# A change to a kernel

A Trainium2 kernel in Tile. Each change is traced through the code before it is run; then its result is given, and at the end why.

## The inputs

From the reference program:

~~~python
kernel_name = 'mk_adj_preln_d4_adj_64_1af81e'
~~~

The reference program's inputs, by name, type and shape:

~~~text
x: float32 [4096, 64]
adj: float32 [4096, 4096]
L0_gnn_r: float32 [1]
L0_gnn_w_att: float32 [128, 1]
L0_gnn_b_att: float32 [1]
L1_gnn_W: float32 [128, 64]
L1_gnn_b: float32 [64]
L2_gnn_W: float32 [2, 128, 64]
L3_gnn_weight: float32 [64, 64]
L3_gnn_bias: float32 [64]
~~~

## The kernel

This version passes the check below. Parts that the changes do not touch are left out, as marked.

~~~python
from contextlib import ExitStack
import concourse.bass as bass
import concourse.tile as tile
from concourse import mybir
from concourse._compat import with_exitstack
F32 = mybir.dt.float32
BF16 = mybir.dt.bfloat16
FP8 = mybir.dt.float8e4
I16 = mybir.dt.int16
I32 = mybir.dt.int32
U32 = mybir.dt.uint32
AF = mybir.ActivationFunctionType
ALU = mybir.AluOpType
AX = mybir.AxisListType
P = 128
N = 4096
D = 64
NCH = N // P
QW = 1024
NQ = N // QW
NB = QW // 512
QCH = QW // P
GC = 2
NG = NCH // GC
LN_EPS = 1e-5
MIN_NORM = 1e-15
EPS = 0.004
L2_EPS = 1e-12
T_MAX = 1.0 - 2.0**-23
T_SMALL2 = 1e-12
NOISE2 = 2e-13
RSQRT_MIN = 1e-26
MAX_NEIGH = 100
UNIT = 2.0**7
UNIT_F = 2.0**23
NW = N // 16
NS = 8
GRP = 8
NE = GRP + 1
DQ = D + 1
TW = D + 4
def general(ctx, tc, x_in, adj_t, r_in, w_att, b_att, w1, b1, w2, w3, b3, out):
    nc = tc.nc
    V, S, G, T = nc.vector, nc.scalar, nc.gpsimd, nc.tensor
    keep = ctx.enter_context(tc.tile_pool(name="keep", bufs=1))
    adjp = ctx.enter_context(tc.tile_pool(name="adjp", bufs=3))
    psum = ctx.enter_context(tc.tile_pool(name="psum", bufs=1, space=bass.MemoryType.PSUM))
    def mm_bank(name):
        return psum.tile([P, 512], F32, tag="mm", bufs=4, name=name)
    def acc_banks(q, name):
        return [psum.tile([P, 512], F32, tag=f"acc{NB * (q % 2) + b}", name=f"{name}{q}_{b}") for b in range(NB)]
    def load_adj(q, g, name):
        t = adjp.tile([P, GC, QW], F32, tag="adj", name=f"{name}_adj{q}_{g}")
        nc.sync.dma_start(
            t, adj_t[g * GC * P : (g + 1) * GC * P, q * QW : (q + 1) * QW].rearrange("(c p) i -> p c i", p=P)
        )
        return t
    x = keep.tile([P, NCH, D], F32, name="x")
    nc.sync.dma_start(x, x_in)
    r_t = keep.tile([P, 1], F32, name="r_t")
    nc.scalar.dma_start(r_t, r_in[None, :].to_broadcast([P, 1]))
    batt_t = keep.tile([P, 1], F32, name="batt_t")
    nc.scalar.dma_start(batt_t, b_att[None, :].to_broadcast([P, 1]))
    watt_t = keep.tile([P, 2, D], F32, name="watt_t")
# ... lines 65 to 67 left out
    w1_t = keep.tile([D, 2, D], F32, name="w1_t")
    nc.scalar.dma_start(w1_t, w1.rearrange("(s d) e -> d s e", s=2))
    w2_t = keep.tile([D, 4, D], F32, name="w2_t")
    nc.scalar.dma_start(w2_t, w2.rearrange("k (s d) e -> d (k s) e", s=2))
    w3_t = keep.tile([D, D], F32, name="w3_t")
    nc.scalar.dma_start(w3_t, w3)
    b1_t = keep.tile([P, D], F32, name="b1_t")
    nc.scalar.dma_start(b1_t, b1[None, :].to_broadcast([P, D]))
    b3_t = keep.tile([P, D], F32, name="b3_t")
    nc.scalar.dma_start(b3_t, b3[None, :].to_broadcast([P, D]))
    diff = keep.tile([P, P], F32, name="diff")
    G.iota(diff, pattern=[[1, P]], base=0, channel_multiplier=-1, allow_small_or_imprecise_dtypes=True)
    ident = keep.tile([P, P], F32, name="ident")
    V.tensor_scalar(ident, diff, 0.0, None, op0=ALU.is_equal)
    two_t = keep.tile([P, 1], F32, name="two_t")
    V.memset(two_t, 2.0)
    def over_d(a, n=NCH):
        return a[:, :, None].to_broadcast([P, n, D])
    def along_d(w, n=NCH):
        return w[:, None, :].to_broadcast([P, n, D])
    def sum_d(out_, a):
        V.tensor_reduce(out_, a, AX.X, ALU.add)
    def root(pool, a, n, name):
        s = pool.tile([P, n], F32, tag=f"rt_s{n}", name=f"{name}_s")
        S.activation(s, a, AF.Sqrt)
        inv = pool.tile([P, n], F32, tag=f"rt_i{n}", name=f"{name}_i")
        V.reciprocal(inv, s)
        q = pool.tile([P, n], F32, tag=f"rt_q{n}", name=f"{name}_q")
        V.tensor_mul(q, a, inv)
        V.tensor_add(q, q, s)
        V.tensor_scalar_mul(s, q, 0.5)
        V.reciprocal(inv, s)
        return s, inv
    def layernorm_relu(pool, h, name):
        st = pool.tile([P, NCH], F32, tag="ln_st", name=f"{name}_st")
        cen = pool.tile([P, NCH, D], F32, tag="ln_c", name=f"{name}_c")
        sq = pool.tile([P, NCH, D], F32, tag="ln_sq", name=f"{name}_sq")
# ... lines 105 to 108 left out
        var = pool.tile([P, NCH], F32, tag="ln_v", name=f"{name}_v")
        sum_d(var, sq)
        V.tensor_scalar(var, var, 1.0 / D, LN_EPS, op0=ALU.mult, op1=ALU.add)
        _, inv = root(pool, var, NCH, name)
        V.tensor_mul(cen, cen, over_d(inv))
        V.tensor_scalar_max(h, cen, 0.0)
    def transpose_rows(dst, src, cols, name):
        for m in range(NCH // 4):
            pt = mm_bank(f"{name}_t{m}")
            for k in range(4):
                T.transpose(pt[:cols, k * P : (k + 1) * P], src[:, 4 * m + k, :], ident)
            if m % 2:
                V.tensor_copy(dst[:, m * 512 : (m + 1) * 512], pt[:cols, :])
            else:
                S.copy(dst[:, m * 512 : (m + 1) * 512], pt[:cols, :])
    def adj_product(stat, cols, name, done):
        for q in range(NQ):
            acc = acc_banks(q, name)
# ... lines 127 to 136 left out
    with tc.tile_pool(name="l0", bufs=1) as l0:
        hv = l0.tile([P, NCH, D + 1], F32, name="hv")
        h = hv[:, :, :D]
        rhs = l0.tile([D + 3, N], F32, name="rhs")
        lden = l0.tile([D + 2, N], F32, name="lden")
        ldis = l0.tile([D + 2, N], F32, name="ldis")
        sel = l0.tile([D + 3, P], F32, name="sel")
        V.tensor_copy(sel, ident[: D + 3, D + 2 : D + 3].to_broadcast([D + 3, P]))
        def small(name):
            return l0.tile([P, NCH], F32, name=name)
        def scalar(name):
            return l0.tile([P, 1], F32, name=name)
# ... lines 149 to 156 left out
        V.tensor_scalar(kap_t, c_t, MIN_NORM, T_SMALL2, op0=ALU.mult, op1=ALU.max)
# ... lines 158 to 160 left out
        with tc.tile_pool(name="l0s", bufs=1) as l0s:
            layernorm_relu(l0s, h, "ln0")
            sq = l0s.tile([P, NCH, D], F32, tag="ln_sq", name="sq0")
# ... lines 164 to 169 left out
            pn = l0s.tile([P, NCH], F32, name="pn")
# ... lines 171 to 173 left out
            tcl = l0s.tile([P, NCH], F32, name="tcl")
            V.tensor_scalar_min(tcl, tn, T_MAX)
            y1 = l0s.tile([P, NCH], F32, name="y1")
            V.tensor_scalar_add(y1, tcl, 1.0)
            la = l0s.tile([P, NCH], F32, name="la")
            lb = l0s.tile([P, NCH], F32, name="lb")
# ... lines 180 to 185 left out
            att = l0s.tile([P, NCH], F32, name="att")
            V.tensor_mul(att, la, lb)
            V.tensor_scalar_mul(att, att, 0.5)
            left = l0s.tile([P, NCH], F32, name="left")
# ... lines 190 to 195 left out
            aug = l0s.tile([P, NCH, D + 3], F32, name="aug")
# ... lines 197 to 201 left out
            augl = l0s.tile([P, NCH, D + 2], F32, name="augl")
# ... lines 203 to 209 left out
        vu = l0.tile([P, NCH, D + 1], F32, name="vu")
        def work(tag, name, **kw):
            return l0w.tile([P, GC, QW], F32, tag=tag, name=name, **kw)
# ... lines 213 to 232 left out
        def stage2(q, g, st):
            for c in range(GC):
                gap, y, e, y1 = (st[k][:, c, :] for k in ("gap", "y", "e", "den"))
                V.scalar_tensor_tensor(e, e, -10.0 / 3.0, e, op0=ALU.add, op1=ALU.mult)
                V.scalar_tensor_tensor(y, e, 5.0, y, op0=ALU.add, op1=ALU.mult)
                V.scalar_tensor_tensor(gap, y, 0.375, gap, op0=ALU.mult, op1=ALU.mult)
                V.tensor_scalar_min(gap, gap, T_MAX)
                V.tensor_scalar_add(y1, gap, 1.0)
# ... lines 241 to 263 left out
        def finish(q, acc):
            vt = l0w.tile([D + 1, QW], F32, tag="vt", bufs=1, name=f"vt{q}")
            for b in range(NB):
                S.copy(vt[:, b * 512 : (b + 1) * 512], acc[b][: D + 1, :])
            for m in range(QCH // 4):
                pt = mm_bank(f"vut{q}_{m}").rearrange("p (k d) -> p k d", k=4)
                for k in range(4):
                    col = (4 * m + k) * P
                    T.transpose(pt[:, k, : D + 1], vt[:, col : col + P], ident[: D + 1, : D + 1])
                n = q * QCH + 4 * m
                S.copy(vu[:, n : n + 4, :], pt[:, :, : D + 1])
        steps = [(q, g) for q in range(NQ) for g in range(NG)]
        state, lefts, accs = {}, {}, {}
        with tc.tile_pool(name="l0w", bufs=2) as l0w:
            for k in range(len(steps) + 1):
                if k < len(steps):
                    q, g = steps[k]
                    if g == 0:
                        lefts[q] = l0w.tile([P, QW], F32, tag="left", name=f"left{q}")
# ... lines 283 to 298 left out
        with tc.tile_pool(name="l0e", bufs=1) as l0e:
            def t1(name):
                return l0e.tile([P, NCH], F32, name=name)
            t = l0e.tile([P, NCH, D], F32, name="t_e")
            sup = l0e.tile([P, NCH, D], F32, name="sup")
# ... lines 304 to 346 left out
    lp = ctx.enter_context(tc.tile_pool(name="lp", bufs=2))
    lw = ctx.enter_context(tc.tile_pool(name="lw", bufs=2))
    ls = ctx.enter_context(tc.tile_pool(name="ls", bufs=1))
    ha = lp.tile([P, NCH, D + 1], F32, tag="h", name="h1")
    V.memset(ha[:, :, D : D + 1], 1.0)
    layernorm_relu(ls, ha[:, :, :D], "ln1")
    h_t = lp.tile([D, N], F32, tag="ht", name="h1t")
    transpose_rows(h_t, ha[:, :, :D], D, "h1t")
    one_t = keep.tile([P, 1], F32, name="one_t")
    V.memset(one_t, 1.0)
    def l1_done(q, acc):
        ag = lw.tile([D + 1, QW], F32, tag="ag", name=f"ag1_{q}")
        z = lw.tile([P, QCH, D], F32, tag="z", name=f"z1_{q}")
        dg = lw.tile([P, QCH], F32, tag="dg", name=f"dg{q}")
# ... lines 361 to 384 left out
        sq = lw.tile([P, QCH, D], F32, tag="zsq", name=f"zsq{q}")
        V.tensor_mul(sq, z, z)
        nr = lw.tile([P, QCH], F32, tag="nr", name=f"nr{q}")
        sum_d(nr, sq)
        V.tensor_scalar_max(nr, nr, L2_EPS * L2_EPS)
        _, inr = root(lw, nr, QCH, f"nr{q}")
# ... lines 391 to 394 left out
    cur = lp.tile([P, NCH, D], F32, tag="h", name="h2")
    layernorm_relu(ls, cur, "ln2")
    for hop in range(2):
        cur_t = lp.tile([D, N], F32, tag="ht", name=f"h2t{hop}")
        transpose_rows(cur_t, cur, D, f"h2t{hop}")
        nxt = lp.tile([P, NCH, D], F32, tag="h", name=f"hop{hop}") if hop == 0 else None
        def l2_done(q, acc, hop=hop, cur_t=cur_t, nxt=nxt):
            ag = lw.tile([D + 1, QW], F32, tag="ag", name=f"ag2_{hop}_{q}")
# ... lines 403 to 413 left out
            else:
                z = lw.tile([P, QCH, D], F32, tag="z", name=f"z2_{q}")
# ... lines 416 to 419 left out
    h3 = lp.tile([P, NCH, D], F32, tag="h", name="h3")
    layernorm_relu(ls, h3, "ln3")
    h3_t = lp.tile([D, N], F32, tag="ht", name="h3t")
    transpose_rows(h3_t, h3, D, "h3t")
    supp = lp.tile([P, NCH, D], F32, tag="h", name="supp")
# ... lines 425 to 431 left out
    tri_f = keep.tile([P, P], F32, name="tri_f")
    tri = keep.tile([P, P], BF16, name="tri")
    fill_f = keep.tile([P, P], F32, name="fill_f")
    fill = keep.tile([P, P], BF16, name="fill")
# ... lines 436 to 439 left out
    for q in range(NQ):
        acc = acc_banks(q, "l3")
        cnt = [mm_bank(f"cnt{q}_{b}") for b in range(NB)]
        pend = None
        def product(item):
            n, wt = item
            for b in range(NB):
                T.matmul(
                    acc[b][:D, :], supp[:, n, :], wt[:, b * 512 : (b + 1) * 512],
                    start=(n == NCH - 1), stop=(n == 0),
                )
        for g in reversed(range(NG)):
            a = load_adj(q, g, "l3")
            mask = lw.tile([P, GC, QW], BF16, tag="mask", name=f"mask{q}_{g}")
            V.tensor_scalar(mask, a, 0.0, None, op0=ALU.not_equal)
            for c in reversed(range(GC)):
                n = g * GC + c
                first, last = n == NCH - 1, n == 0
                wt = lw.tile([P, QW], F32, tag="wt", bufs=3, name=f"wt{q}_{n}")
# ... lines 459 to 477 left out
        ot = lw.tile([D + 1, QW], F32, tag="ag", name=f"ot{q}")
# ... lines 479 to 483 left out
        z = lw.tile([P, QCH, D], F32, tag="z", name=f"z3_{q}")
        rows = slice(q * QCH, (q + 1) * QCH)
        V.tensor_add(z, po, x[:, rows, :])
        nc.sync.dma_start(out[:, rows, :], z)
def neighbours(ctx, tc, x_in, x, sh, adj_t, over):
    nc = tc.nc
    V, S, G, T = nc.vector, nc.scalar, nc.gpsimd, nc.tensor
    l0 = ctx.enter_context(tc.tile_pool(name="l0", bufs=1))
    l0w = ctx.enter_context(tc.tile_pool(name="l0w", bufs=2))
    l0e = ctx.enter_context(tc.tile_pool(name="l0e", bufs=1))
    strm = ctx.enter_context(tc.tile_pool(name="strm", bufs=4))
    dram = ctx.enter_context(tc.tile_pool(name="dram", bufs=1, space=bass.MemoryType.DRAM))
    psum = ctx.enter_context(tc.tile_pool(name="psum0", bufs=1, space=bass.MemoryType.PSUM))
    def block(name):
        return l0w.tile([P, 8, D], F32, tag="block", bufs=6, name=name)
    def load(b, v):
        a = strm.tile([P, 4, 512], F32, tag="a", name=f"a0_{b}_{v}")
        nc.sync.dma_start(
            a, adj_t[v * 4 * P : (v + 1) * 4 * P, b * 512 : (b + 1) * 512].rearrange("(c p) i -> p c i", p=P)
        )
        return a
    nc.sync.dma_start(x, x_in)
    pidx = l0.tile([P, 1], I32, name="pidx")
    G.iota(pidx, pattern=[[0, 1]], base=0, channel_multiplier=1)
    p32_f = l0.tile([P, 1], F32, name="p32_f")
    G.iota(p32_f, pattern=[[0, 1]], base=0, channel_multiplier=NCH, allow_small_or_imprecise_dtypes=True)
    io8 = l0.tile([P, 8], F32, name="io8")
    G.iota(io8, pattern=[[1, 8]], base=1, channel_multiplier=0, allow_small_or_imprecise_dtypes=True)
    word_b = l0.tile([1, NCH, 8], BF16, name="word_b")
    G.iota(word_b, pattern=[[1, NCH], [NCH, 8]], base=0, channel_multiplier=0, allow_small_or_imprecise_dtypes=True)
    ones1 = l0.tile([1, P], BF16, name="ones1")
    V.memset(ones1, 1.0)
    noff = l0.tile([P, GRP, 16], F32, name="noff")
# ... lines 517 to 520 left out
    pr_i = l0.tile([P, 1], I32, name="pr_i")
    pc_i = l0.tile([P, 1], I32, name="pc_i")
    pc_f = l0.tile([P, 1], F32, name="pc_f")
    cc = l0.tile([P, 8], F32, name="cc")
    wpack = l0.tile([P, 8], BF16, name="wpack")
    V.tensor_scalar(pr_i, pidx, 15, None, op0=ALU.bitwise_and)
    V.tensor_scalar(pc_i, pidx, 4, None, op0=ALU.logical_shift_right)
    V.tensor_scalar_add(pc_f, pc_i, 1.0)
    V.tensor_scalar(cc, io8, pc_f, None, op0=ALU.is_equal)
    V.tensor_scalar(pr_i, pr_i, 127 + 8, None, op0=ALU.add)
    V.tensor_scalar(pr_i, pr_i, 23, None, op0=ALU.logical_shift_left)
    V.tensor_scalar_mul(wpack, cc, pr_i.bitcast(F32))
    def scalar(name):
        return l0.tile([P, 1], F32, name=name)
# ... lines 535 to 543 left out
    V.tensor_scalar(kap_t, c_t, MIN_NORM, T_SMALL2, op0=ALU.mult, op1=ALU.max)
    rc_t, irc_t = sh.root(l0, c_t, 1, "rc")
    def bc(a, n):
        return a[:, :, None].to_broadcast([P, a.shape[1], n])
    def inv_root(a, n, name):
        y = l0e.tile([P, n], F32, tag=f"ir_y{n}", name=f"{name}_y")
        e = l0e.tile([P, n], F32, tag=f"ir_e{n}", name=f"{name}_e")
        S.activation(y, a, AF.Abs_reciprocal_sqrt)
        yield 0.1
        V.tensor_mul(e, y, y)
        yield 0.2
        V.tensor_mul(e, e, a)
        yield 0.2
        V.scalar_tensor_tensor(e, e, -10.0 / 3.0, e, op0=ALU.add, op1=ALU.mult)
        yield 0.2
        V.scalar_tensor_tensor(y, e, 5.0, y, op0=ALU.add, op1=ALU.mult)
        yield 0.2
        V.tensor_scalar_mul(y, y, 0.375)
        yield 0.2
        return y
    def drain(gen):
        try:
            while True:
                next(gen)
        except StopIteration as end:
            return end.value
    tab = l0.tile([P, NCH, TW], F32, name="tab")
    h = tab[:, :, :D]
    x2 = l0.tile([P, NCH], F32, name="x2")
    left = l0.tile([P, NCH], F32, name="left")
    beta = l0.tile([P, NCH], F32, name="beta")
    clipb = l0.tile([P, NCH], F32, name="clipb")
    rows_d = dram.tile([N + 1, TW], F32, name="rows_d")
    none = l0.tile([1, TW], F32, name="none")
    V.memset(none, 0.0)
    nc.scalar.dma_start(rows_d[0:1, :], none)
    def row(name):
        return l0.tile([P, NCH], F32, name=name)
    def rows_of(m):
        return slice(8 * m, 8 * m + 8)
    def row_stage():
        st, var, right = row("st"), row("var"), row("right")
        cens = []
        for m in range(NQ):
            V.tensor_reduce(st[:, rows_of(m)], x[:, rows_of(m), :], AX.X, ALU.add)
            V.tensor_scalar_mul(st[:, rows_of(m)], st[:, rows_of(m)], 1.0 / D)
            cen, sq = l0w.tile([P, 8, D], F32, tag="cen", bufs=4, name=f"cen{m}"), block(f"sq{m}")
            V.tensor_sub(cen, x[:, rows_of(m), :], bc(st[:, rows_of(m)], D))
            S.activation(sq, cen, AF.Square)
            V.tensor_reduce(var[:, rows_of(m)], sq, AX.X, ALU.add)
            cens.append(cen)
        V.tensor_scalar(var, var, 1.0 / D, LN_EPS, op0=ALU.mult, op1=ALU.add)
        _, inv = sh.root(l0, var, NCH, "ln0")
        for m in range(NQ):
            V.tensor_mul(cens[m], cens[m], bc(inv[:, rows_of(m)], D))
            S.activation(h[:, rows_of(m), :], cens[m], AF.Relu)
            sq, sr = block(f"sqx{m}"), block(f"sqr{m}")
            S.activation(sq, h[:, rows_of(m), :], AF.Square)
            G.tensor_mul(sr, h[:, rows_of(m), :], sh.wr_t[:, None, :].to_broadcast([P, 8, D]))
            V.tensor_reduce(x2[:, rows_of(m)], sq, AX.X, ALU.add)
            V.tensor_reduce(right[:, rows_of(m)], sr, AX.X, ALU.add)
        pn, tcl, y1, la, lb = row("pn"), row("tcl"), row("y1"), row("la"), row("lb")
        V.tensor_scalar_max(pn, x2, MIN_NORM)
        iv = drain(inv_root(pn, NCH, "att"))
        V.tensor_mul(tcl, pn, iv)
        V.tensor_scalar(tcl, tcl, rc_t, T_MAX, op0=ALU.mult, op1=ALU.min)
        V.tensor_scalar_add(y1, tcl, 1.0)
        S.activation(la, y1, AF.Ln)
        S.activation(lb, y1, AF.Ln, scale=-1.0, bias=two_t)
        V.tensor_scalar(iv, iv, irc_t, 0.5, op0=ALU.mult, op1=ALU.mult)
        V.scalar_tensor_tensor(tcl, y1, -1.0, tcl, op0=ALU.add, op1=ALU.subtract)
        V.tensor_copy(tab[:, :, D + 1], x2)
        V.tensor_scalar(tab[:, :, D], x2, c_t, 1.0, op0=ALU.mult, op1=ALU.add)
        V.tensor_scalar_mul(pn, x2, c_t)
        V.tensor_scalar(tab[:, :, D + 3], pn, NOISE2, RSQRT_MIN, op0=ALU.mult, op1=ALU.add)
        V.tensor_sub(la, la, lb)
        V.scalar_tensor_tensor(la, tcl, -2.0, la, op0=ALU.mult, op1=ALU.add)
        V.tensor_mul(la, la, iv)
        V.tensor_mul(tab[:, :, D + 2], right, la)
        nc.scalar.dma_start(rows_d[1:, :].rearrange("(p n) w -> p n w", p=P), tab)
        return la
    def row_rest(att):
        for m in range(NQ):
            sq = block(f"sql_{m}")
            G.tensor_mul(sq, h[:, rows_of(m), :], sh.wl_t[:, None, :].to_broadcast([P, 8, D]))
            V.tensor_reduce(left[:, rows_of(m)], sq, AX.X, ALU.add)
        V.tensor_mul(left, left, att)
        V.tensor_scalar_add(left, left, sh.batt_t)
        V.tensor_scalar(beta, x2, negc_t, 1.0, op0=ALU.mult, op1=ALU.add)
        V.tensor_scalar_max(clipb, beta, MIN_NORM)
    keys = {}
    def pack(u):
        b, part = divmod(u, 2)
        if part == 0:
            keys[b] = l0w.tile([P, 4, NW], F32, tag="keys", bufs=2, name=f"keys{b}")
        pk = psum.tile([P, 4, 16, 8], F32, tag="k", bufs=2, name=f"pk{u}")
        at = slice(part * 16, part * 16 + 16)
        T.matmul(
            pk.rearrange("p k j w -> p k (j w)"), ones1,
            word_b[:, None, at, :].rearrange("p k j w -> p k (j w)").to_broadcast([1, 4, 128]),
            start=True, stop=False, skip_group_check=True,
        )
        for v in range(4):
            bits = load(b, part * 4 + v).bitcast(BF16).rearrange("p j (k i b) -> p j k i b", k=4, b=2)
            for j in range(4):
                for k in range(4):
                    T.matmul(
                        pk[:, k, 4 * v + j, :], bits[:, j, k, :, 1], wpack,
                        start=False, stop=(v == 3 and j == 3), skip_group_check=True,
                    )
            if v < 3:
                yield
        S.copy(keys[b][:, :, part * 128 : part * 128 + 128], pk.rearrange("p k j w -> p k (j w)"))
        yield
    BLOCKS = [(b // 2, b % 2 * 4, 4) for b in range(8)]
    flags = l0.tile([P, len(BLOCKS), 4], F32, name="flags")
    V.memset(flags, 0.0)
    idx, own, mks, rems = {}, {}, {}, {}
    def lists(nb):
        g, k0, nl = BLOCKS[nb]
        def tile_(tag, shape, dt=F32):
            return l0e.tile([P] + shape, dt, tag=f"{tag}{nl}", name=f"{tag}_{nb}")
        if k0 == 0:
            idx[g] = l0w.tile([P, NE, NS], U32, tag="idx", name=f"idx{g}")
            rems[g] = l0w.tile([P, GRP, 48], F32, tag="rem", name=f"rem{g}")
        rem = rems[g]
        k16 = tile_("k16", [nl, 16])
        scr = tile_("scr", [NW])
        for k in range(nl):
            kk = keys[2 * g + (k0 + k) // 4][:, (k0 + k) % 4, :]
# ... lines 674 to 688 left out
        V.tensor_scalar(wi, ki, 8, None, op0=ALU.logical_shift_right)
# ... lines 690 to 713 left out
        yield 0.9
        if k0 + nl < GRP:
            return
        ov, ovm, of = (l0e.tile([P, NS], F32, tag=t, name=f"{t}{g}") for t in ("ov", "ovm", "of"))
        oi, oj = (l0e.tile([P, NS], I32, tag=t, name=f"{t}{g}") for t in ("oi", "oj"))
        mks[g] = l0w.tile([P, NS], F32, tag="mk", name=f"mk{g}")
        own[g] = l0w.tile([P, NS], U32, tag="own", name=f"own{g}")
        rf = rem.rearrange("p k w -> p (k w)")
        V.max(ov, rf)
        V.match_replace(rf, ov, rf, 0.0)
        V.tensor_reduce(flags[:, nb, 2:3], rf, AX.X, ALU.max)
        yield 1.6
        V.tensor_copy(oi, ov)
# ... lines 727 to 729 left out
        V.tensor_scalar(oj, oi, 13, None, op0=ALU.logical_shift_right)
        V.tensor_scalar(ovm, ov, 0.0, None, op0=ALU.is_gt)
        V.scalar_tensor_tensor(mks[g], oj, 1.0, ovm, op0=ALU.add, op1=ALU.mult)
# ... lines 733 to 737 left out
    es, his, s_e = {}, {}, {}
    def fetch(dst, at):
        G.indirect_dma_start(
            out=dst, out_offset=None, in_=rows_d, in_offset=bass.IndirectOffsetOnAxis(ap=at, axis=0),
            bounds_check=N,
        )
    def gather(t):
        g, k = divmod(t, NE)
        if k == 0:
            es[g] = l0w.tile([P, NE, NS, TW], F32, tag="es", bufs=3, name=f"es{g}")
        for s in range(NS):
            fetch(es[g][:, k, s, :], idx[g][:, k, s : s + 1])
        if k == GRP:
            his[g] = l0w.tile([P, NS, TW], F32, tag="hi", bufs=2, name=f"hi{g}")
            for s in range(NS):
                fetch(his[g][:, s, :], own[g][:, s : s + 1])
    def chunk(t):
        g, k = divmod(t, NE)
        if k == 0:
            s_e[g] = l0w.tile([P, NE, NS], F32, tag="s_e", name=f"s_e{g}")
        hi = his[g][:, :, :D] if k == GRP else h[:, g * 8 + k, None, :].to_broadcast([P, NS, D])
        pd = block(f"pd{t}")
        V.tensor_mul(pd, es[g][:, k, :, :D], hi)
        V.tensor_reduce(s_e[g][:, k, :], pd, AX.X, ALU.add)
    def scalars(g):
        ne = NE * NS
        def tile_(tag, shape):
            return l0e.tile([P] + shape, F32, tag=tag, name=f"{tag}{g}")
        def flat(a):
            return a.rearrange("p k s -> p (k s)")
        tiles = slice(g * GRP, g * GRP + GRP)
# ... lines 769 to 771 left out
        on, lo = tile_("on", [NS, GRP]), tile_("lo", [NS, GRP])
# ... lines 773 to 783 left out
        V.tensor_scalar(gap, se, m2c_t, None, op0=ALU.mult)
        V.tensor_mul(den, x2i, xj)
        yield 0.4
        V.scalar_tensor_tensor(den, den, c2_t, gap, op0=ALU.mult, op1=ALU.add)
        V.tensor_scalar(den, den, 1.0, MIN_NORM, op0=ALU.add, op1=ALU.max)
        yield 0.4
        V.tensor_add(pr, x2i, xj)
        V.scalar_tensor_tensor(pr, pr, c_t, gap, op0=ALU.mult, op1=ALU.add)
        yield 0.4
        V.scalar_tensor_tensor(gap, den, kap_t, pr, op0=ALU.mult, op1=ALU.max)
# ... lines 794 to 806 left out
        V.scalar_tensor_tensor(y, e, 5.0, y, op0=ALU.add, op1=ALU.mult)
        yield 0.2
        V.scalar_tensor_tensor(gap, y, 0.375, gap, op0=ALU.mult, op1=ALU.mult)
# ... lines 810 to 815 left out
        S.activation(e, den, AF.Ln, scale=-1.0, bias=two_t)
# ... lines 817 to 826 left out
        pv = psum.tile([P, 2, 512], F32, tag="v", bufs=2, name=f"v{g}")
# ... lines 828 to 838 left out
        for s in range(NS):
            vo = l0w.tile([P, GRP, DQ], F32, tag="vo", bufs=2, name=f"vo{g}_{s}")
# ... lines 841 to 849 left out
    def finish(g, pv):
        rows = slice(g * 8, g * 8 + 8)
        hh, xi, cb = h[:, rows, :], x2[:, rows], clipb[:, rows]
        def t1(name):
            return l0e.tile([P, 8], F32, tag=f"f_{name}", name=f"f_{name}{g}")
        def sum_d(o, a):
            V.tensor_reduce(o, a, AX.X, ALU.add)
        def by4(a):
            return a.rearrange("p (h k) d -> p h k d", h=2)
        t, sup = block(f"f_t{g}"), l0e.tile([P, 8, D], F32, tag="f_sup", name=f"f_sup{g}")
# ... lines 860 to 888 left out
        V.scalar_tensor_tensor(a, a, rc_t, den, op0=ALU.mult, op1=ALU.mult)
        S.activation(f, a, AF.Tanh)
        yield 0.5
        V.scalar_tensor_tensor(f, f, irc_t, iun, op0=ALU.mult, op1=ALU.mult)
# ... lines 893 to 897 left out
        V.tensor_scalar(a, xy, twoc_t, 1.0, op0=ALU.mult, op1=ALU.add)
# ... lines 899 to 901 left out
        V.scalar_tensor_tensor(den, den, c2_t, a, op0=ALU.mult, op1=ALU.add)
        V.scalar_tensor_tensor(a, y2, c_t, a, op0=ALU.mult, op1=ALU.add)
# ... lines 904 to 942 left out
    with tc.manual_schedule(engines=engines):
        units = [pack(u) for u in range(16)]
        done_u = [0]
        def pack_some(n):
            while n and done_u[0] < 16:
                try:
                    next(units[done_u[0]])
                    n -= 1
                except StopIteration:
                    done_u[0] += 1
        att = row_stage()
        pack_some(8)
        current = []
        todo = [lists(nb) for nb in range(len(BLOCKS))]
# ... lines 957 to 959 left out
        row_rest(att)
        pack_some(8)
        side = []
        def portion(cost):
            turn = 0
            while cost > 0 and (side or current):
                pool = side if side and (turn % 2 == 0 or not current) else current
                turn += 1
                try:
                    cost -= next(pool[0])
                except StopIteration:
                    pool.pop(0)
        begin = {0: 1, 5: 2, 9: 3, 13: 4, 17: 5, 21: 6, 25: 7}
        need = {2, 7, 11, 16, 20, 25, 29}
        for t in range(NQ * NE):
            g, k = divmod(t, NE)
            pack_some(2)
            if t in begin:
                current.append(todo.pop(0))
            if t in need:
                while current:
                    drain(current.pop(0))
            if t + 2 < NQ * NE:
                gather(t + 2)
            if k == GRP:
                while side:
                    drain(side.pop(0))
            chunk(t)
            if k == GRP:
                side.append(scalars(g))
            portion(5.0)
        while side:
            drain(side.pop(0))
        V.tensor_reduce(over, flags.rearrange("p b f -> p (b f)"), AX.X, ALU.add)
def layers123(ctx, tc, x, sh, adj_t, out):
    nc = tc.nc
    V, S, G, T = nc.vector, nc.scalar, nc.gpsimd, nc.tensor
    ident, diff, b1_t, b3_t, wab, w3_t, root = sh.ident, sh.diff, sh.b1_t, sh.b3_t, sh.wab, sh.w3_t, sh.root
    def over_d(a, n=NCH):
        return a[:, :, None].to_broadcast([P, n, D])
    def along_d(w, n=NCH):
        return w[:, None, :].to_broadcast([P, n, D])
    def sum_d(out_, a):
        V.tensor_reduce(out_, a, AX.X, ALU.add)
    GR = 8
    res = ctx.enter_context(tc.tile_pool(name="res", bufs=1))
    lw = ctx.enter_context(tc.tile_pool(name="lw", bufs=2))
    psum = ctx.enter_context(tc.tile_pool(name="psum2", bufs=1, space=bass.MemoryType.PSUM))
    a8 = res.tile([P, NCH, N], FP8, name="a8")
    base = res.tile([P, NCH, D], F32, name="base")
    idb = res.tile([P, P], BF16, name="idb")
    V.tensor_copy(idb, ident)
    def bank(tag, name, bufs=2):
        return psum.tile([P, 512], F32, tag=tag, bufs=bufs, name=name)
    def ln_group(m, name):
        cen = lw.tile([P, GR, D], F32, tag="ln_h", name=f"{name}_h{m}")
        sh.ln_group(lw, x[:, m * GR : (m + 1) * GR, :], cen, f"{name}_{m}")
        return cen
    def weigh(m, h, y3, w, name, bias=None):
        for k2 in range(GR // 4):
# ... lines 1020 to 1023 left out
            ht = lw.tile([D, 512], F32, tag="ht", name=f"{name}_h{n0}")
# ... lines 1025 to 1032 left out
            rest = lw.tile([P, 4, D], F32, tag="rest", bufs=1, name=f"{name}_r{n0}")
# ... lines 1034 to 1041 left out
    def joined(acc, agg):
        V.tensor_reduce(agg, acc[:, :, : 3 * D].rearrange("p k (s d) -> p k d s", s=3), AX.X, ALU.add)
    def product(y3, cols, name, done, itself=False):
        for m in range(NCH // GR):
            agg = lw.tile([P, GR, D], F32, tag="agg", name=f"{name}_agg{m}")
            accs = []
            for k in range(GR):
                n = m * GR + k
                if k % 2 == 0:
                    acc = bank("acc", f"{name}_acc{n}", bufs=4).rearrange("p (k e) -> p k e", k=2)
                    accs.append(acc)
                for c in range(NCH):
                    T.matmul(
                        acc[:, k % 2, :cols], a8[:, c, n * P : (n + 1) * P], y3[:, c, :cols],
                        start=(c == 0), stop=(c == NCH - 1 and not itself),
                    )
                if itself:
                    T.matmul(acc[:, k % 2, :cols], idb, y3[:, n, :cols], start=False, stop=True)
                if k % 2 == 1:
                    done(m, k // 2, acc, agg)
    y3 = res.tile([P, NCH, 3 * D + 2], BF16, name="y3_a")
# ... lines 1063 to 1066 left out
    def l1_done(m, k2, acc, agg):
        if k2 == 0:
            dgs[m] = lw.tile([P, GR], F32, tag="dg", name=f"dg{m}")
# ... lines 1070 to 1080 left out
        sq = lw.tile([P, GR, D], F32, tag="sq", name=f"zsq{m}")
        V.tensor_mul(sq, z, z)
        nr = lw.tile([P, GR], F32, tag="nr", name=f"nr{m}")
        sum_d(nr, sq)
        V.tensor_scalar_max(nr, nr, L2_EPS * L2_EPS)
        _, inr = root(lw, nr, GR, f"nr{m}")
        V.tensor_mul(z, z, over_d(inr, GR))
        V.tensor_add(x[:, rows, :], x[:, rows, :], z)
    SC = 4
    with tc.tile_pool(name="strm", bufs=3) as strm:
        for b in range(N // 512):
            cols = slice(b * 512, (b + 1) * 512)
            for g in range(NCH // SC):
                a = strm.tile([P, SC, 512], F32, tag="a", name=f"a{b}_{g}")
                nc.sync.dma_start(
                    a, adj_t[g * SC * P : (g + 1) * SC * P, cols].rearrange("(c p) i -> p c i", p=P)
                )
                dst = a8[:, g * SC : (g + 1) * SC, cols]
                if g % 2 == 0:
                    V.tensor_copy(dst, a, saturate=False)
                else:
                    S.copy(dst, a, saturate=False)
    product(y3, 3 * D + 1, "l1", l1_done, itself=True)
    late = ctx.enter_context(tc.tile_pool(name="late", bufs=1))
    y3s = [y3, late.tile([P, NCH, 3 * D + 2], BF16, name="y3_b")]
    y3 = y3s[1]
    for m in range(NCH // GR):
        weigh(m, ln_group(m, "ln2"), y3, wab[:, 1, :, :].rearrange("d s e -> d (s e)"), "l2")
    y3b = y3s[0]
    hops = {}
    def l2_done(m, k2, acc, agg):
        pair = agg[:, 2 * k2 : 2 * k2 + 2, :]
        joined(acc, pair)
        V.tensor_add(pair, pair, base[:, m * GR + 2 * k2 : m * GR + 2 * k2 + 2, :])
        if k2 == GR // 2 - 1:
            S.activation(agg, agg, AF.Tanh)
            weigh(m, agg, y3b, wab[:, 2, :, :].rearrange("d s e -> d (s e)"), "l2b")
    product(y3, 3 * D, "l2a", l2_done)
    def l2b_done(m, k2, acc, agg):
        pair = agg[:, 2 * k2 : 2 * k2 + 2, :]
        joined(acc, pair)
        V.tensor_add(pair, pair, base[:, m * GR + 2 * k2 : m * GR + 2 * k2 + 2, :])
        if k2 == GR // 2 - 1:
            rows = slice(m * GR, (m + 1) * GR)
            S.activation(agg, agg, AF.Tanh)
            V.tensor_add(x[:, rows, :], x[:, rows, :], agg)
    product(y3b, 3 * D, "l2b", l2b_done)
    y3 = y3s[1]
# ... lines 1129 to 1131 left out
    tri_f = res.tile([P, P], F32, name="tri_f")
    tri = res.tile([P, P], BF16, name="tri")
    fill_f = res.tile([P, P], F32, name="fill_f")
    fill = res.tile([P, P], BF16, name="fill")
    low_t = res.tile([P, 1], F32, name="low_t")
# ... lines 1137 to 1141 left out
    def weighted(q, accs, item):
        c, wts = item
        for k in range(8):
            T.matmul(
                accs[k // 2][:, k % 2, : 3 * D], wts[k // 4][:, (k % 4) * P : (k % 4 + 1) * P].bitcast(BF16),
                y3[:, c, : 3 * D], start=(c == NCH - 1 and k % 2 == 0), stop=(c == 0), skip_group_check=True,
            )
    for q in range(NQ):
        accs = [bank("acc", f"l3_acc{q}_{k}", bufs=4).rearrange("p (k e) -> p k e", k=2) for k in range(4)]
        cnt = [bank("t" if b else "u", f"cnt{q}_{b}") for b in range(2)]
        pend = None
        for c in reversed(range(NCH)):
            head_, last = c == NCH - 1, c == 0
            masks = [a8[:, c, q * QW + b * 512 : q * QW + (b + 1) * 512] for b in range(2)]
            for b in range(2):
                T.matmul(cnt[b], tri, masks[b], start=head_, stop=last, skip_group_check=True)
            wts = [late.tile([P, 512], I16, tag=f"wt{b}", bufs=3, name=f"wt{q}_{c}_{b}") for b in range(2)]
            if pend is not None:
# ... lines 1160 to 1168 left out
        agg = lw.tile([P, GR, D], F32, tag="agg", name=f"l3_agg{q}")
        for k2 in range(4):
            joined(accs[k2], agg[:, 2 * k2 : 2 * k2 + 2, :])
        z = lw.tile([P, GR, D], F32, tag="sq", name=f"z3_{q}")
        V.scalar_tensor_tensor(z, agg, 2.0**27, x[:, rows, :], op0=ALU.mult, op1=ALU.add)
        nc.sync.dma_start(out[:, rows, :], z)
class Shared:
    def __init__(self, ctx, tc, x_in, r_in, w_att, b_att, w1, b1, w2, w3, b3):
        nc = tc.nc
        self.nc = nc
        keep = ctx.enter_context(tc.tile_pool(name="keep", bufs=1))
        self.x = keep.tile([P, NCH, D], F32, name="x")
        self.r_t = keep.tile([P, 1], F32, name="r_t")
        nc.scalar.dma_start(self.r_t, r_in[None, :].to_broadcast([P, 1]))
        self.batt_t = keep.tile([P, 1], F32, name="batt_t")
        nc.scalar.dma_start(self.batt_t, b_att[None, :].to_broadcast([P, 1]))
        self.wl_t = keep.tile([P, D], F32, name="wl_t")
        nc.scalar.dma_start(self.wl_t, w_att[:D, :].rearrange("d o -> o d").to_broadcast([P, D]))
        self.wr_t = keep.tile([P, D], F32, name="wr_t")
        nc.scalar.dma_start(self.wr_t, w_att[D:, :].rearrange("d o -> o d").to_broadcast([P, D]))
        self.wab = keep.tile([D, 3, 2, D], F32, name="wab")
# ... lines 1190 to 1192 left out
        self.w3_t = keep.tile([D, D], F32, name="w3_t")
        nc.scalar.dma_start(self.w3_t, w3)
        self.b1_t = keep.tile([P, D], F32, name="b1_t")
        nc.scalar.dma_start(self.b1_t, b1[None, :].to_broadcast([P, D]))
        self.b3_t = keep.tile([P, D], F32, name="b3_t")
        nc.scalar.dma_start(self.b3_t, b3[None, :].to_broadcast([P, D]))
        self.diff = keep.tile([P, P], F32, name="diff")
# ... lines 1200 to 1202 left out
        self.ident = keep.tile([P, P], F32, name="ident")
        nc.vector.tensor_scalar(self.ident, self.diff, 0.0, None, op0=ALU.is_equal)
    def root(self, pool, a, n, name):
        V, S = self.nc.vector, self.nc.scalar
        s = pool.tile([P, n], F32, tag=f"rt_s{n}", name=f"{name}_s")
        S.activation(s, a, AF.Sqrt)
        inv = pool.tile([P, n], F32, tag=f"rt_i{n}", name=f"{name}_i")
        V.reciprocal(inv, s)
        q = pool.tile([P, n], F32, tag=f"rt_q{n}", name=f"{name}_q")
        V.tensor_mul(q, a, inv)
        V.tensor_add(q, q, s)
        V.tensor_scalar_mul(s, q, 0.5)
        V.reciprocal(inv, s)
        return s, inv
    def ln_group(self, pool, xx, h, name, block=None):
        V, S = self.nc.vector, self.nc.scalar
        st = pool.tile([P, 8], F32, tag="ln_st", name=f"{name}_st")
        if block is None:
            def block(k):
                return pool.tile([P, 8, D], F32, tag="ln_b", name=k)
        cen, sq = block(f"{name}_c"), block(f"{name}_sq")
# ... lines 1224 to 1227 left out
        var = pool.tile([P, 8], F32, tag="ln_v", name=f"{name}_v")
        V.tensor_reduce(var, sq, AX.X, ALU.add)
        V.tensor_scalar(var, var, 1.0 / D, LN_EPS, op0=ALU.mult, op1=ALU.add)
        _, inv = self.root(pool, var, 8, name)
# ... lines 1232 to 1234 left out
def tile_gnn_stack(ctx: ExitStack, tc: tile.TileContext, x_in, adj_t, r_in, w_att, b_att, w1, b1, w2, w3, b3, out):
    nc = tc.nc
    flag = ctx.enter_context(tc.tile_pool(name="flag", bufs=1))
    over = flag.tile([P, 1], F32, name="over")
    over_i = flag.tile([1, 1], I32, name="over_i")
    with ExitStack() as quick:
        sh = Shared(quick, tc, x_in, r_in, w_att, b_att, w1, b1, w2, w3, b3)
        with ExitStack() as first:
            neighbours(first, tc, x_in, sh.x, sh, adj_t, over)
        with tc.tile_pool(name="psumf", bufs=1, space=bass.MemoryType.PSUM) as pf:
            one = flag.tile([P, 1], F32, name="one")
            nc.vector.memset(one, 1.0)
            po = pf.tile([P, 512], F32, name="po")
            nc.tensor.matmul(po[:1, :1], over, one, start=True, stop=True)
            nc.vector.tensor_scalar(over_i, po[:1, :1], 0.0, None, op0=ALU.is_gt)
        with ExitStack() as rest:
            layers123(rest, tc, sh.x, sh, adj_t, out)
    more = nc.values_load(over_i, min_val=0, max_val=1)
    with tc.If(more > 0):
        with ExitStack() as slow:
            general(slow, tc, x_in, adj_t, r_in, w_att, b_att, w1, b1, w2, w3, b3, out)
def kernel(x, adj, L0_gnn_r, L0_gnn_w_att, L0_gnn_b_att, L1_gnn_W, L1_gnn_b, L2_gnn_W, L3_gnn_weight, L3_gnn_bias):
    import numpy as np
# ... lines 1258 to 1273 left out
    for name, a in given.items():
        a = np.ascontiguousarray(a)
        arrays[f"in_{name}"] = a
        args.append(nc.dram_tensor(f"in_{name}", a.shape, mybir.dt.from_np(a.dtype), kind="ExternalInput").ap())
    args.append(nc.dram_tensor("out_0", (P, NCH, D), F32, kind="ExternalOutput").ap())
# ... lines 1279 to 1283 left out
~~~

## The check

Each version is built for the chip and then run in the instruction-level simulator with its race detector on. The run must end, and the outputs must be finite and agree with the reference within bounds. A version can fail by a data race, a semaphore race, a deadlock, NaN or inf, wrong values, a read of memory that it has not written, or a refusal by the build. The simulator fills memory that was never written with NaN and refuses most reads of bytes that still belong to an earlier tile. Tile gives a tile its slot at its first write; tiles of one tag take their slots in the order in which the code first writes them, while other ready work may be reordered; a deadlock over slots is found when the kernel is built. The race detector takes semaphore waits and drains, with what follows from them, as order. Queue order serves between TensorE's matmuls and transposes, except in the row-tile case below; on another engine it does not order a compute instruction's write after an earlier compute instruction's read, whatever the distance. It also counts as data races, when nothing orders them, two engines on one PSUM bank and 32-partition quadrant, reads included; two matmuls from different row tiles of one tiling mode into one bank and quadrant; and two Pool instructions in which different Q7 cores both read or both write the same 16 partitions, the cores being counted from each operand's start partition. A wait on an engine's compute instruction covers its earlier compute instructions. Most reads of SBUF or PSUM bytes last written under another tensor's name are refused, padding included.

## Change 1, to the kernel above

~~~diff
--- before.py
+++ after.py
@@ -39,6 +39,8 @@
 NE = GRP + 1
 DQ = D + 1
 TW = D + 4
+NR = N // 512
+EARLY = 4
 def general(ctx, tc, x_in, adj_t, r_in, w_att, b_att, w1, b1, w2, w3, b3, out):
     nc = tc.nc
     V, S, G, T = nc.vector, nc.scalar, nc.gpsimd, nc.tensor
@@ -485,17 +487,17 @@
         rows = slice(q * QCH, (q + 1) * QCH)
         V.tensor_add(z, po, x[:, rows, :])
         nc.sync.dma_start(out[:, rows, :], z)
-def neighbours(ctx, tc, x_in, x, sh, adj_t, over):
+def neighbours(ctx, tc, x_in, x, sh, adj_t, adj8, a8, over):
     nc = tc.nc
     V, S, G, T = nc.vector, nc.scalar, nc.gpsimd, nc.tensor
     l0 = ctx.enter_context(tc.tile_pool(name="l0", bufs=1))
     l0w = ctx.enter_context(tc.tile_pool(name="l0w", bufs=2))
     l0e = ctx.enter_context(tc.tile_pool(name="l0e", bufs=1))
-    strm = ctx.enter_context(tc.tile_pool(name="strm", bufs=4))
-    dram = ctx.enter_context(tc.tile_pool(name="dram", bufs=1, space=bass.MemoryType.DRAM))
+    strm = ctx.enter_context(tc.tile_pool(name="strm", bufs=3))
+    dram = ctx.enter_context(tc.tile_pool(name="dram0", bufs=1, space=bass.MemoryType.DRAM))
     psum = ctx.enter_context(tc.tile_pool(name="psum0", bufs=1, space=bass.MemoryType.PSUM))
     def block(name):
-        return l0w.tile([P, 8, D], F32, tag="block", bufs=6, name=name)
+        return l0w.tile([P, 8, D], F32, tag="block", bufs=4, name=name)
     def load(b, v):
         a = strm.tile([P, 4, 512], F32, tag="a", name=f"a0_{b}_{v}")
         nc.sync.dma_start(
@@ -602,6 +604,7 @@
             G.tensor_mul(sr, h[:, rows_of(m), :], sh.wr_t[:, None, :].to_broadcast([P, 8, D]))
             V.tensor_reduce(x2[:, rows_of(m)], sq, AX.X, ALU.add)
             V.tensor_reduce(right[:, rows_of(m)], sr, AX.X, ALU.add)
+            G.tensor_mul(cens[m], h[:, rows_of(m), :], sh.wl_t[:, None, :].to_broadcast([P, 8, D]))
         pn, tcl, y1, la, lb = row("pn"), row("tcl"), row("y1"), row("la"), row("lb")
         V.tensor_scalar_max(pn, x2, MIN_NORM)
         iv = drain(inv_root(pn, NCH, "att"))
@@ -621,12 +624,10 @@
         V.tensor_mul(la, la, iv)
         V.tensor_mul(tab[:, :, D + 2], right, la)
         nc.scalar.dma_start(rows_d[1:, :].rearrange("(p n) w -> p n w", p=P), tab)
-        return la
-    def row_rest(att):
+        return la, cens
+    def row_rest(att, cens):
         for m in range(NQ):
-            sq = block(f"sql_{m}")
-            G.tensor_mul(sq, h[:, rows_of(m), :], sh.wl_t[:, None, :].to_broadcast([P, 8, D]))
-            V.tensor_reduce(left[:, rows_of(m)], sq, AX.X, ALU.add)
+            V.tensor_reduce(left[:, rows_of(m)], cens[m], AX.X, ALU.add)
         V.tensor_mul(left, left, att)
         V.tensor_scalar_add(left, left, sh.batt_t)
         V.tensor_scalar(beta, x2, negc_t, 1.0, op0=ALU.mult, op1=ALU.add)
@@ -635,16 +636,21 @@
     def pack(u):
         b, part = divmod(u, 2)
         if part == 0:
-            keys[b] = l0w.tile([P, 4, NW], F32, tag="keys", bufs=2, name=f"keys{b}")
+            keys[b] = l0w.tile([P, 4, NW], F32, tag="keys", bufs=3, name=f"keys{b}")
         pk = psum.tile([P, 4, 16, 8], F32, tag="k", bufs=2, name=f"pk{u}")
-        at = slice(part * 16, part * 16 + 16)
+        chunks = slice(part * 16, part * 16 + 16)
         T.matmul(
             pk.rearrange("p k j w -> p k (j w)"), ones1,
-            word_b[:, None, at, :].rearrange("p k j w -> p k (j w)").to_broadcast([1, 4, 128]),
+            word_b[:, None, chunks, :].rearrange("p k j w -> p k (j w)").to_broadcast([1, 4, 128]),
             start=True, stop=False, skip_group_check=True,
         )
         for v in range(4):
-            bits = load(b, part * 4 + v).bitcast(BF16).rearrange("p j (k i b) -> p j k i b", k=4, b=2)
+            at = part * 4 + v
+            a = load(b, at)
+            f8 = strm.tile([P, 4, 512], FP8, tag="f8", name=f"f8_{b}_{at}")
+            S.copy(f8, a, saturate=False)
+            nc.scalar.dma_start(adj8[b][:, 4 * at : 4 * at + 4, :], f8)
+            bits = a.bitcast(BF16).rearrange("p j (k i b) -> p j k i b", k=4, b=2)
             for j in range(4):
                 for k in range(4):
                     T.matmul(
@@ -664,7 +670,7 @@
         def tile_(tag, shape, dt=F32):
             return l0e.tile([P] + shape, dt, tag=f"{tag}{nl}", name=f"{tag}_{nb}")
         if k0 == 0:
-            idx[g] = l0w.tile([P, NE, NS], U32, tag="idx", name=f"idx{g}")
+            idx[g] = l0w.tile([P, NE, NS], U32, tag="idx", bufs=4, name=f"idx{g}")
             rems[g] = l0w.tile([P, GRP, 48], F32, tag="rem", name=f"rem{g}")
         rem = rems[g]
         k16 = tile_("k16", [nl, 16])
@@ -716,8 +722,8 @@
             return
         ov, ovm, of = (l0e.tile([P, NS], F32, tag=t, name=f"{t}{g}") for t in ("ov", "ovm", "of"))
         oi, oj = (l0e.tile([P, NS], I32, tag=t, name=f"{t}{g}") for t in ("oi", "oj"))
-        mks[g] = l0w.tile([P, NS], F32, tag="mk", name=f"mk{g}")
-        own[g] = l0w.tile([P, NS], U32, tag="own", name=f"own{g}")
+        mks[g] = l0w.tile([P, NS], F32, tag="mk", bufs=4, name=f"mk{g}")
+        own[g] = l0w.tile([P, NS], U32, tag="own", bufs=4, name=f"own{g}")
         rf = rem.rearrange("p k w -> p (k w)")
         V.max(ov, rf)
         V.match_replace(rf, ov, rf, 0.0)
@@ -744,7 +750,7 @@
     def gather(t):
         g, k = divmod(t, NE)
         if k == 0:
-            es[g] = l0w.tile([P, NE, NS, TW], F32, tag="es", bufs=3, name=f"es{g}")
+            es[g] = l0w.tile([P, NE, NS, TW], F32, tag="es", bufs=2, name=f"es{g}")
         for s in range(NS):
             fetch(es[g][:, k, s, :], idx[g][:, k, s : s + 1])
         if k == GRP:
@@ -950,14 +956,14 @@
                     n -= 1
                 except StopIteration:
                     done_u[0] += 1
-        att = row_stage()
+        att, cens = row_stage()
         pack_some(8)
         current = []
         todo = [lists(nb) for nb in range(len(BLOCKS))]
         drain(todo.pop(0))
         gather(0)
         gather(1)
-        row_rest(att)
+        row_rest(att, cens)
         pack_some(8)
         side = []
         def portion(cost):
@@ -969,11 +975,14 @@
                     cost -= next(pool[0])
                 except StopIteration:
                     pool.pop(0)
-        begin = {0: 1, 5: 2, 9: 3, 13: 4, 17: 5, 21: 6, 25: 7}
+        begin = {0: 1, 4: 2, 6: 3, 8: 4, 10: 5, 12: 6, 14: 7}
         need = {2, 7, 11, 16, 20, 25, 29}
         for t in range(NQ * NE):
             g, k = divmod(t, NE)
-            pack_some(2)
+            pack_some(4)
+            if t == 14:
+                for b in range(EARLY):
+                    nc.sync.dma_start(a8[b], adj8[b])
             if t in begin:
                 current.append(todo.pop(0))
             if t in need:
@@ -981,17 +990,17 @@
                     drain(current.pop(0))
             if t + 2 < NQ * NE:
                 gather(t + 2)
-            if k == GRP:
+            if k == GRP - 2:
                 while side:
                     drain(side.pop(0))
             chunk(t)
             if k == GRP:
                 side.append(scalars(g))
-            portion(5.0)
+            portion(9.0)
         while side:
             drain(side.pop(0))
         V.tensor_reduce(over, flags.rearrange("p b f -> p (b f)"), AX.X, ALU.add)
-def layers123(ctx, tc, x, sh, adj_t, out):
+def layers123(ctx, tc, x, sh, adj8, a8, out):
     nc = tc.nc
     V, S, G, T = nc.vector, nc.scalar, nc.gpsimd, nc.tensor
     ident, diff, b1_t, b3_t, wab, w3_t, root = sh.ident, sh.diff, sh.b1_t, sh.b3_t, sh.wab, sh.w3_t, sh.root
@@ -1005,7 +1014,9 @@
     res = ctx.enter_context(tc.tile_pool(name="res", bufs=1))
     lw = ctx.enter_context(tc.tile_pool(name="lw", bufs=2))
     psum = ctx.enter_context(tc.tile_pool(name="psum2", bufs=1, space=bass.MemoryType.PSUM))
-    a8 = res.tile([P, NCH, N], FP8, name="a8")
+    for b in range(EARLY, NR):
+        a8.append(res.tile([P, NCH, 512], FP8, name=f"a8_{b}"))
+        nc.sync.dma_start(a8[b], adj8[b])
     base = res.tile([P, NCH, D], F32, name="base")
     idb = res.tile([P, P], BF16, name="idb")
     V.tensor_copy(idb, ident)
@@ -1052,7 +1063,7 @@
                     accs.append(acc)
                 for c in range(NCH):
                     T.matmul(
-                        acc[:, k % 2, :cols], a8[:, c, n * P : (n + 1) * P], y3[:, c, :cols],
+                        acc[:, k % 2, :cols], a8[n // 4][:, c, n % 4 * P : (n % 4 + 1) * P], y3[:, c, :cols],
                         start=(c == 0), stop=(c == NCH - 1 and not itself),
                     )
                 if itself:
@@ -1086,20 +1097,6 @@
         _, inr = root(lw, nr, GR, f"nr{m}")
         V.tensor_mul(z, z, over_d(inr, GR))
         V.tensor_add(x[:, rows, :], x[:, rows, :], z)
-    SC = 4
-    with tc.tile_pool(name="strm", bufs=3) as strm:
-        for b in range(N // 512):
-            cols = slice(b * 512, (b + 1) * 512)
-            for g in range(NCH // SC):
-                a = strm.tile([P, SC, 512], F32, tag="a", name=f"a{b}_{g}")
-                nc.sync.dma_start(
-                    a, adj_t[g * SC * P : (g + 1) * SC * P, cols].rearrange("(c p) i -> p c i", p=P)
-                )
-                dst = a8[:, g * SC : (g + 1) * SC, cols]
-                if g % 2 == 0:
-                    V.tensor_copy(dst, a, saturate=False)
-                else:
-                    S.copy(dst, a, saturate=False)
     product(y3, 3 * D + 1, "l1", l1_done, itself=True)
     late = ctx.enter_context(tc.tile_pool(name="late", bufs=1))
     y3s = [y3, late.tile([P, NCH, 3 * D + 2], BF16, name="y3_b")]
@@ -1152,7 +1149,7 @@
         pend = None
         for c in reversed(range(NCH)):
             head_, last = c == NCH - 1, c == 0
-            masks = [a8[:, c, q * QW + b * 512 : q * QW + (b + 1) * 512] for b in range(2)]
+            masks = [a8[2 * q + b][:, c, :] for b in range(2)]
             for b in range(2):
                 T.matmul(cnt[b], tri, masks[b], start=head_, stop=last, skip_group_check=True)
             wts = [late.tile([P, 512], I16, tag=f"wt{b}", bufs=3, name=f"wt{q}_{c}_{b}") for b in range(2)]
@@ -1238,9 +1235,13 @@
     over = flag.tile([P, 1], F32, name="over")
     over_i = flag.tile([1, 1], I32, name="over_i")
     with ExitStack() as quick:
+        dram = quick.enter_context(tc.tile_pool(name="dram", bufs=1, space=bass.MemoryType.DRAM))
+        adj8 = [dram.tile([P, NCH, 512], FP8, name=f"adj8_{b}") for b in range(NR)]
+        early = quick.enter_context(tc.tile_pool(name="early", bufs=1))
+        a8 = [early.tile([P, NCH, 512], FP8, name=f"a8_{b}") for b in range(EARLY)]
         sh = Shared(quick, tc, x_in, r_in, w_att, b_att, w1, b1, w2, w3, b3)
         with ExitStack() as first:
-            neighbours(first, tc, x_in, sh.x, sh, adj_t, over)
+            neighbours(first, tc, x_in, sh.x, sh, adj_t, adj8, a8, over)
         with tc.tile_pool(name="psumf", bufs=1, space=bass.MemoryType.PSUM) as pf:
             one = flag.tile([P, 1], F32, name="one")
             nc.vector.memset(one, 1.0)
@@ -1248,7 +1249,7 @@
             nc.tensor.matmul(po[:1, :1], over, one, start=True, stop=True)
             nc.vector.tensor_scalar(over_i, po[:1, :1], 0.0, None, op0=ALU.is_gt)
         with ExitStack() as rest:
-            layers123(rest, tc, sh.x, sh, adj_t, out)
+            layers123(rest, tc, sh.x, sh, adj8, a8, out)
     more = nc.values_load(over_i, min_val=0, max_val=1)
     with tc.If(more > 0):
         with ExitStack() as slow:
~~~

### Trace

1. Diff, in order.
   - Constants `NR` = 8 and `EARLY` = 4.
   - `neighbours` takes `adj8`, `a8`; `strm` goes from 4 bufs to 3; the DRAM pool is renamed `dram0`; `block` goes from 6 bufs to 4.
   - A Pool multiply writes `cens[m]`, and `row_rest` reads it.
   - `keys` goes from 2 bufs to 3; `at` becomes `chunks`; a new tag `f8` gets a Scalar copy and a Scalar-queue DMA to `adj8[b]`.
   - `idx`, `mk`, `own` go to 4 bufs; `es` goes from 3 to 2.
   - `begin` is earlier, `pack_some(4)`, loads of `a8[0..3]` at t == 14, side drain at k == 6, `portion(9.0)`.
   - `layers123` loads `a8[4..7]` and loses its stream; matmul and mask indices change.
   - New pools `dram` and `early`.

2. Layout of `adj8`. Unit u has b = u // 2 and part = u % 2, so `at` = 4*part + v runs 0..7. `load(b, at)` brings rows at*512..at*512+511 as "(c p)", columns b*512 on. It goes to `adj8[b][:, 4*at : 4*at+4, :]`. First: chunks 0..3. Last (part 1, v 3): at = 7, chunks 28..31. All 32 chunks are written. The old `a8[:, g*4:(g+1)*4, cols]` held the same rows and columns. In `product`, n = 5 read columns 640..767; the new form reads `a8[1]` columns 128..255, which is 640. n = 31 reads `a8[7]` columns 384..511. For masks, q = 3, b = 1 gives `a8[7]`, columns 3584 on. All agree.

3. Operands. `S.copy(f8, a, saturate=False)` is the cast the removed stream did. The DMA from `f8` is FP8 to FP8, so no cast is asked of a queue that, by the Trainium skill's DMA page, cannot cast. `bits` is still a bitcast of the same fp32 tile, now `a`.

4. Is `adj8` complete before the read at t == 14? Each `pack` yields four times. The two `pack_some(8)` calls finish units 0..3; then t = 0 does unit 4, t = 3 unit 7, t = 11 unit 15. `adj8[3]` is issued whole by t = 3, and `adj8[7]` by t = 11, ahead of `layers123`. Different DMA queues give no order by themselves, but these are pool tiles whose write-then-read dependencies Tile turns into waits.

5. `cens`. Tag "cen" has four slots and four tiles. `S.activation(h..., cens[m], Relu)` reads the tile, then Pool overwrites it with h * wl, then `row_rest` reduces it. The Pool write already depends on the Relu output, and both tiles are tracked. All operands are SBUF and start at partition 0, so each Q7 core stays on its own 16 partitions.

6. `es` with two slots. `es[2]` is first written by `gather(18)` at t = 16 and needs `es[0]` free. `scalars(0)` is appended at t = 8 and drained at k == 6 of group 1, t = 15. `es[3]` is first written at t = 25; `scalars(1)` starts at 17 and drains at 24. The new drain point supplies the missing slot. `his[2]` is written at t = 24, after `scalars(0)` has gone.

7. Are lists ready for the gathers? `gather(9)` at t = 7 follows the drain at 7, which clears lists 2 and 3. `gather(18)` at t = 16 follows the drain at 16, by which lists 4 to 7 have all begun (8, 10, 12, 14). `idx`, `own`, `mk` have one slot per group, so no early list waits on a late gather.

8. `keys` with three slots. `keys[b]` is first written by the copy of unit 2b, at t = 2(b-2) for b >= 2.
   - `keys[3]`, t = 2, needs list 0: drained before the loop.
   - `keys[4]`, t = 4, needs list 1: drained at 2.
   - `keys[5]`, t = 6, needs list 2, begun at 4, with no drain before 7.
   - `keys[6]`, t = 8, needs list 3: drained at 7.
   - `keys[7]`, t = 10, needs list 4, begun at 8, with no drain before 11.

   Data readiness holds: `keys[7]` is complete at 11, list 7 begins at 14.

9. Can the two undrained cases lock? At t = 6 list 2 has had two portions alone, 18 units. At t = 10 list 4 has had two portions shared with `scalars(0)`. Turns alternate per yield: visible side yields in `scalars` are 0.2 to 0.4, visible list yields 0.9 and 1.6, so the list takes most of 18. If list 4 were unfinished, the Scalar copy of unit 14 would wait on later Vector reads, while Vector could wait on `scalars(0)` activations queued behind that copy: a cycle. The yields of lines 674 to 713 are left out, so list cost cannot be totalled. Lists 2 and 4 are even, so they return after `yield 0.9` without the overflow tail. At t = 6 no side work exists, so even a late list 2 has no visible Scalar dependency to close a cycle.

10. `block` with four slots. `f_t{g}` in `finish` lives across yields while each `chunk` takes one slot. A fourth `pd` while it lives would need a slot that an earlier `pd` has freed. Group 1 begins its side work at t = 17, when no lists remain, and has 9 units per trip; group 0 shares until its drain at 15, which precedes `chunk(15)`. If `f_t0` is first written at t = 11 or later, only `pd12` to `pd14` intervene. Earlier starts need an earlier `pd` freed before a fourth is written. The body is partly left out; a cycle on `block` stays a possibility, not a finding.

11. SBUF in `neighbours`, KiB per partition: `early` 64; `keep` about 12; `l0` about 12.6; visible `l0w`: block 8, cen 8, keys 12, es 38.25, hi 4.25, vo 4.1, rem 3, small about 2, near 79.5; `strm` 3*(8+2) = 30. The sum is near 198 against about 208 usable (SBUF page of the Trainium skill). `l0e` has 10 or so left; its printed tiles (`scr` 1, `f_sup` 2, many of 0.25 to 0.3) are small, but several declarations are left out, so no exact total. In `layers123` `a8` is still 128 KiB and the 24 KiB stream is gone.

12. PSUM: `k` 2 banks plus `v` 2 tiles of 2 banks is 6, unchanged. `f8` with three slots: the writer is Scalar and the reader a DMA whose completion Tile waits for. Three `a` slots are released by matmuls and the cast, none of which waits on a later load.

13. Weighing. Indices, dtypes and dependencies close. The riskiest new access is the load `nc.sync.dma_start(a8[b], adj8[b])`, closed by the unit count of step 4. What remains is a slot cycle on `keys` or `block`, or a tight SBUF sum, each resting on unseen lines; the visible costs lean towards fitting. The forecast is a pass, with deadlock the main alternative.

Verdict before the run: it passes the check (chance of passing: 69 in 100).

### Result

The version passed the check.

## Why change 1 passed

A near version deadlocked:

~~~text
DeadlockException: Deadlock detected!
Tile keys6_1889 (needed by I-1976, InstTensorCopy from kernel.py::662) is waiting for a slot of tag 'keys' of pool 'l0w' (bufs=2); all of that tag's slots are held by keys4_1280, keys5_1563.
Tile a0_6_7_2127 (needed by I-2128, InstDMACopy from kernel.py::503) is waiting for a slot of tag 'a' of pool 'strm' (bufs=3); all of that tag's slots are held by a0_6_4_2064, a0_6_5_2085, a0_6_6_2106.
If the tiles on a line above must be live at the same time, raise bufs= for their tag or give some of them another tag.
  line 1280, in kernel: with tile.TileContext(nc) as tc:
~~~

From that version to this one:

~~~diff
--- before.py
+++ after.py
@@ -498,5 +498,5 @@
     psum = ctx.enter_context(tc.tile_pool(name="psum0", bufs=1, space=bass.MemoryType.PSUM))
     def block(name):
-        return l0w.tile([P, 8, D], F32, tag="block", bufs=6, name=name)
+        return l0w.tile([P, 8, D], F32, tag="block", bufs=4, name=name)
     def load(b, v):
         a = strm.tile([P, 4, 512], F32, tag="a", name=f"a0_{b}_{v}")
@@ -637,5 +637,5 @@
         b, part = divmod(u, 2)
         if part == 0:
-            keys[b] = l0w.tile([P, 4, NW], F32, tag="keys", bufs=2, name=f"keys{b}")
+            keys[b] = l0w.tile([P, 4, NW], F32, tag="keys", bufs=3, name=f"keys{b}")
         pk = psum.tile([P, 4, 16, 8], F32, tag="k", bufs=2, name=f"pk{u}")
         chunks = slice(part * 16, part * 16 + 16)
@@ -671,5 +671,5 @@
             return l0e.tile([P] + shape, dt, tag=f"{tag}{nl}", name=f"{tag}_{nb}")
         if k0 == 0:
-            idx[g] = l0w.tile([P, NE, NS], U32, tag="idx", name=f"idx{g}")
+            idx[g] = l0w.tile([P, NE, NS], U32, tag="idx", bufs=4, name=f"idx{g}")
             rems[g] = l0w.tile([P, GRP, 48], F32, tag="rem", name=f"rem{g}")
         rem = rems[g]
@@ -723,6 +723,6 @@
         ov, ovm, of = (l0e.tile([P, NS], F32, tag=t, name=f"{t}{g}") for t in ("ov", "ovm", "of"))
         oi, oj = (l0e.tile([P, NS], I32, tag=t, name=f"{t}{g}") for t in ("oi", "oj"))
-        mks[g] = l0w.tile([P, NS], F32, tag="mk", name=f"mk{g}")
-        own[g] = l0w.tile([P, NS], U32, tag="own", name=f"own{g}")
+        mks[g] = l0w.tile([P, NS], F32, tag="mk", bufs=4, name=f"mk{g}")
+        own[g] = l0w.tile([P, NS], U32, tag="own", bufs=4, name=f"own{g}")
         rf = rem.rearrange("p k w -> p (k w)")
         V.max(ov, rf)
@@ -991,5 +991,5 @@
             if t + 2 < NQ * NE:
                 gather(t + 2)
-            if k == GRP:
+            if k == GRP - 2:
                 while side:
                     drain(side.pop(0))
~~~

The easiest break is the slot of a new `keys` tile. `keys[b]` takes it at `S.copy(keys[b]...)`, and list nb is the reader of `keys[nb]`. With `pack_some(4)`, `keys[6]` is written at t = 8, before list 4 is appended in that trip. With two slots it must replace `keys[4]`, whose readers come later. That is the message: `keys6_1889` waits while `keys4_1280` and `keys5_1563` hold both slots. Scalar stops at that copy. The casts of `a0_6_4` to `a0_6_6`, queued behind it at t = 9, then never free their slots, hence the second line, `a0_6_7_2127`.

`keys[4]` and `keys[5]` were equally early yet got slots. New at t = 8 is `side.append(scalars(g))`; `portion` takes `side` first, so Vector likely waited on a `scalars(0)` activation behind the stopped copy, ahead of list 4. The message does not name that edge.

`tag="keys", bufs=3` makes `keys[6]` replace `keys[3]`, whose list is drained at t = 7. `keys[7]` at t = 10 replaces `keys[4]`, and the passing build shows no slot cycle there. That a slot is given at first write comes from the check's text; that `keys4` and `keys5` still held theirs comes from the message. The near version gives no program, so nothing reaches a chip; this version on a chip: not run.

The trace in hindsight. The forecast was right. Steps 8 and 9 decided it: the slot table for `keys`, then the cycle of a Scalar copy waiting on Vector reads while Vector waits on `scalars(0)` activations. The near version deadlocked one tile earlier, at `keys[6]`, likely by that same cycle. Step 12 left out that the casts releasing `a` stand behind the `keys` copy on Scalar, the message's second line. Steps 9 and 10 rested on yields and a `finish` body that are left out, and step 11 on an incomplete space sum. The pass settles these for the build: no cycle on `keys` or `block`, and the space fits.

To carry over. When producer trips are moved earlier against their consumers, tabulate for each rotating tag the trip of the first write and the trip where the displaced tile's last reader is issued. Where the writer comes first, check whether the reader's engine can wait on work queued behind that writer.
